# A change to a kernel

A Trainium2 kernel in raw Bass. Each change is traced through the code before it is run; then its result is given, and at the end why.

## The inputs

From the reference program:

~~~python
kernel_name = 'mk_hybrid_d1_jaxref_r8_a5a37f'
~~~

The reference program's inputs, by name, type and shape:

~~~text
L0_attn_a_x: float32 [4, 1024, 128]
L0_attn_a_cos: float32 [256, 128]
L0_attn_a_sin: float32 [256, 128]
L0_attn_a_Wq: float32 [128, 1024]
L0_attn_a_Wk: float32 [128, 3072]
L0_attn_a_Wv: float32 [128, 3072]
L0_attn_a_Wb: float32 [128, 24]
L0_attn_a_Wa: float32 [128, 8]
L0_attn_a_A_log: float32 [8]
L0_attn_a_dt_bias: float32 [8]
L0_attn_a_conv_q: float32 [1024, 4]
L0_attn_a_conv_k: float32 [3072, 4]
L0_attn_a_conv_v: float32 [3072, 4]
L0_attn_a_Wg: float32 [128, 1024]
L0_attn_a_rms_weight: float32 [128]
L0_attn_a_Wo: float32 [1024, 128]
L0_attn_b_ln_g: float32 [128]
L0_attn_b_ln_b: float32 [128]
L0_attn_b_Wx: float32 [128, 128]
L0_attn_b_Ww: float32 [128, 128]
L0_attn_b_bw: float32 [128]
L0_attn_b_Wk: float32 [128, 128]
L0_attn_b_Wv: float32 [128, 128]
L0_attn_b_Wr: float32 [128, 128]
L0_attn_b_Wo: float32 [128, 128]
L0_ffn_router_W: float32 [128, 15]
L0_ffn_router_b: float32 [15]
L0_ffn_sW1: float32 [128, 128]
L0_ffn_sb1: float32 [128]
L0_ffn_sW2: float32 [128, 128]
L0_ffn_sb2: float32 [128]
L0_ffn_eW1: float32 [15, 128, 128]
L0_ffn_eb1: float32 [15, 128]
L0_ffn_eW2: float32 [15, 128, 128]
L0_ffn_eb2: float32 [15, 128]
~~~

## The kernel

This version passes the check below. Parts that the changes do not touch are left out, as marked.

~~~python
import math
from contextlib import ExitStack
import numpy as np
import concourse.bass as bass
from concourse import mybir
F32 = mybir.dt.float32
BF16 = mybir.dt.bfloat16
ALU = mybir.AluOpType
ACT = mybir.ActivationFunctionType
AX = mybir.AxisListType
B, T, D = 4, 1024, 128
NTOK = B * T
NH, NHH, TAPS = 8, 3, 4
TC = 32
R = NHH * TC
NCC = 2
SPAN = NCC * TC
U = B * NCC
KSTEPS = T // SPAN
PAD = TAPS - 1
HU = U // 2
TILE = 512
NT = NTOK // TILE
E_N, TOPK = 15, 3
# ... lines 25 to 31 stand in the diff
    c = {
        "c_ident": np.eye(128, dtype=np.float32),
# ... lines 34 to 40 stand in the diff
    }
    a = np.arange(128)
    s, t = a[:, None] % 32, np.arange(32)[None, :]
    bm = [(s == t).astype(np.float32)]
    for l in range(5):
        h = 1 << l
        bm.append(((s // (2 * h) == t // (2 * h)) & (s // h < t // h)).astype(np.float32))
# ... lines 48 to 50 left out
def semaphores(nc, ctx):
    held = []
    def sem(name):
        held.append(nc.alloc_semaphore(name))
        return held[-1]
    def end():
        nc.clear_and_free_semaphores(held)
# ... lines 58 to 96 stand in the diff
        xo = ctx.enter_context(nc.sbuf_tensor("xout", [128, NTOK // 128, D], F32))
        ps = [ctx.enter_context(nc.psum_tensor(f"st{i}", [128, TILE], F32)) for i in range(4)]
        turned, kept, stored = (new_sem(n) for n in ("st_turned", "st_kept", "st_stored"))
        block = ctx.enter_context(nc.Block())
        dst = g.dram["out"].rearrange("b t d -> (b t) d").rearrange("(j p) d -> p j d", p=128)
        @block.tensor
        def _(pe):
            for i in range(NT):
                if i >= 4:
                    pe.wait_ge(kept, i - 3)
                for a in range(4):
                    o = TILE * (i % 2) + 128 * a
                    last = nc.tensor.transpose(ps[i % 4][:, 128 * a:128 * a + 128], g.xT[:, i // 2, o:o + 128], g.ident[:, :])
                last.then_inc(turned, 1)
        @block.scalar
        def _(act):
            for i in range(NT):
                act.wait_ge(turned, i + 1)
                nc.scalar.activation(xo[:, 4 * i:4 * i + 4, :], ps[i % 4][:, :].rearrange("p (a d) -> p a d", a=4), ACT.Copy).then_inc(kept, 1)
        @block.sync
        def _(sp):
            for q in range(4):
                sp.wait_ge(kept, 2 * q + 2)
                sp.dma_start(dst[:, 8 * q:8 * q + 8, :], xo[:, 8 * q:8 * q + 8, :]).then_inc(stored, 16)
            sp.wait_ge(stored, 64)
def layernorm(nc, g, tag, src, affine=None, fetch=None, fetched=None):
    QUARTER = TILE // 4
    EPS = 1e-5
    root_scale, root_bias = (1.0, EPS) if affine is None else (1.0 + EPS, EPS * EPS)
    with ExitStack() as ctx:
        new_sem = semaphores(nc, ctx)
        sb = lambda n, s: ctx.enter_context(nc.sbuf_tensor(tag + n, s, F32))
        pb = lambda n: [ctx.enter_context(nc.psum_tensor(f"{tag}{n}{i}", [128, TILE], F32)) for i in range(2)]
        cen, var, rep = pb("cen"), pb("var"), pb("rep")
        xc = sb("xc", [128, 4, TILE])
        sq = sb("sq", [128, 2, TILE])
        rs = sb("rs", [128, 4, QUARTER])
        eps = sb("eps", [128, 1])
        centred, squared, copied, varied, rooted, inverted, spread, scaled, normed, eps_ready = (
            new_sem(tag + n) for n in ("centred", "squared", "copied", "varied", "rooted", "inverted", "spread", "scaled", "normed", "eps_ready"))
        block = ctx.enter_context(nc.Block())
        if fetch is not None:
            @block.sync
            def _(sp):
                fetch(sp)
        @block.tensor
        def _(pe):
            def centre(i):
                if i >= 2:
                    pe.wait_ge(copied, i - 1)
                nc.tensor.matmul(cen[i % 2][:, :], g.centre[:, :], src(i), start=True, stop=True).then_inc(centred, 1)
# ... lines 148 to 171 left out
        def _(act):
            def take(i):
                act.wait_ge(centred, i + 1)
                if i >= 2:
                    act.wait_ge(varied, i - 1)
                nc.scalar.activation(sq[:, i % 2, :], cen[i % 2][:, :], ACT.Square).then_inc(squared, 1)
                if i >= 4:
                    act.wait_ge(scaled, i - 3)
                nc.scalar.activation(xc[:, i % 4, :], cen[i % 2][:, :], ACT.Copy).then_inc(copied, 1)
            def root(i):
                act.wait_ge(varied, i + 1)
                if i >= 4:
                    act.wait_ge(spread, i - 3)
                nc.scalar.activation(rs[:, i % 4, :], var[i % 2][:, 0:QUARTER], ACT.Sqrt, scale=root_scale, bias=eps[:, :]).then_inc(rooted, 1)
            act.wait_ge(eps_ready, 1)
            take(0)
            take(1)
            for i in range(NT):
                root(i)
                if i + 2 < NT:
                    take(i + 2)
        @block.vector
        def _(dve):
            def invert(i):
                dve.wait_ge(rooted, i + 1)
                nc.vector.reciprocal(rs[:, i % 4, :], rs[:, i % 4, :]).then_inc(inverted, 1)
            def norm(i):
                dve.wait_ge(spread, i + 1)
                dve.wait_ge(copied, i + 1)
                dst = g.xn[:, i // 2, PAD + TILE * (i % 2):PAD + TILE * (i % 2 + 1)]
                if affine is None:
                    nc.vector.tensor_tensor(dst, rep[i % 2][:, :], xc[:, i % 4, :], ALU.mult).then_inc(scaled, 1)
                else:
                    nc.vector.tensor_tensor(xc[:, i % 4, :], rep[i % 2][:, :], xc[:, i % 4, :], ALU.mult).then_inc(normed, 1)
                    dve.wait_ge(normed, i + 1)
                    nc.vector.tensor_scalar(dst, xc[:, i % 4, :], affine[0], affine[1], ALU.mult, ALU.add).then_inc(scaled, 1)
            nc.vector.memset(eps[:, :], root_bias).then_inc(eps_ready, 1)
            invert(0)
            if fetched is not None:
                dve.wait_ge(*fetched)
            for i in range(NT):
                if i + 1 < NT:
                    invert(i + 1)
                norm(i)
# ... lines 216 to 249 stand in the diff
                sp.dma_start(bd[:, :, NC * b:NC * (b + 1)], bsig[TC * b:TC * (b + 1), :, :]).then_inc(b_out, 16)
            sp.wait_ge(b_out, 16 * B)
# ... lines 252 to 347 stand in the diff
    NQ = NS // GROUP
    BACK = 2 * GROUP + 3
    RING = BACK + 5
    SETS = 4
    BLK = R // NHH
    with ExitStack() as ctx:
# ... lines 354 to 361 stand in the diff
        kq = two("kq", [128, U, 128])
        kqgA = two("kqgA", [128, U, 128])
        conv_k, conv_v = sb("conv_k", [128, 4, B, SPAN]), sb("conv_v", [128, NHH, B, SPAN])
# ... lines 365 to 367 left out
        recA = two("recA", [128, U * 128 + U * TC])
# ... lines 369 to 372 left out
        At, X = two("At", [R, BLK, BLK]), two("X", [R, BLK, BLK])
# ... lines 374 to 376 left out
        apkB, Dd = two("apkB", [64, U, 64]), two("Dd", [64, U, 64])
        Yf = two("Yf", [R, U, R])
        Zt = sb("Zt", [R, U, 64])
# ... lines 380 to 382 left out
        S, Sg = two("S", [128, B, 128]), sb("Sg", [128, B, 128])
# ... lines 384 to 388 left out
        pb = lambda n, s: ctx.enter_context(nc.psum_tensor(n, s, F32))
        PP, TG = [pb(f"PP{i}", [128, TILE]) for i in range(2)], pb("TG", [128, U, 128])
# ... lines 391 to 398 left out
        ev = new_sem
        per_c = lambda n: [ev(f"{n}{c}") for c in range(NCC)]
# ... lines 401 to 403 left out
        ktr_mm, ksum_ev, kr_ev, gram_mm, ap_ev, vtr_mm, vr_ev = (per_c(n) for n in ("ktr_mm", "ksum_ready", "kr_ready", "gram_mm", "ap_ready", "vtr_mm", "vr_ready"))
        ss_ev, rinv_ev, step_ev, es_ev, rk_ev = (ev(n) for n in ("ss_ready", "rinv_ready", "step_ready", "es_ready", "rk_ready"))
        zm_mm, zev_ev, wm_mm, w12_ev, m3_mm, yev_ev = (ev(n) for n in ("zm_mm", "z_ready", "wm_mm", "w12_ready", "m3_mm", "y_ready"))
        ks_mm, rhs_ev, w_mm, wev_ev, sr_mm, o_mm, sg_ev, sup_ev, mo_ev = (
            per_c(n) for n in ("ks_mm", "rhs_ready", "w_mm", "w_ready", "s_mm", "o_mm", "sg_ready", "state_ready", "osum_ready"))
        fs_ev, fo_ev, osb_ev, ot_mm, og_ev, out_mm, acc_ev = (ev(n) for n in ("osum_eps_ready", "oscale_ready", "o_ready", "ot_mm", "og_ready", "out_mm", "acc_ready"))
        tm_ev, sub_ev, xinit_ev, xt_ev = (ev(n) for n in ("tm_ready", "sub_ready", "x_zeroed", "xt_ready"))
# ... lines 411 to 417 stand in the diff
            return 0 <= n < NS
        def last_of(n):
            return min(n, NS - 1)
        def slot(n):
            return (n // KSTEPS) % SETS * KSTEPS + n % KSTEPS
# ... lines 423 to 429 left out
        def half(t, hf):
# ... lines 431 to 434 left out
        COST = [0.4 + 0.0041 * (BLK - 1 - j) * (j + 1) for j in range(BLK - 1)]
# ... lines 436 to 442 left out
        def sub_steps(k, spot):
            cells, at = GROUP * SPOTS, k * SPOTS + spot
            total, acc, found = sum(COST), 0.0, []
            for j, c in enumerate(COST):
                if min(cells - 1, int(acc / total * cells)) == at:
                    found.append(j)
                acc += c
            return found
# ... lines 451 to 467 stand in the diff
                need(sp, vsilu_ev, KSTEPS * (h - 1) - 1)
                need(sp, out_mm, KSTEPS * (h - 1) - 1)
                sp.dma_start(wv[h % 2][:, :, :], cols("Wv", 3, h)).then_inc(ld_wv[h % 2], 16)
                sp.dma_start(tv[h % 2][:, :, :], taps("conv_v", h)).then_inc(ld_wv[h % 2], 16)
                sp.dma_start(wg[h % 2][:, :], g.dram["Wg"][:, 128 * h:128 * (h + 1)]).then_inc(ld_wv[h % 2], 16)
                sp.dma_start(wo[h % 2][:, :], g.dram["Wo"][128 * h:128 * (h + 1), :]).then_inc(ld_wv[h % 2], 16)
            def dec_load(N):
                if not live(N):
                    return
# ... lines 477 to 483 stand in the diff
                    return
                need(sp, kqg_ev, N)
                sp.dma_start(kqg_d[slot(N)], kqgA[N % 2][:, :, :].rearrange("p u x -> p (u x)")).then_inc(st_kqg[N % 2], 16)
# ... lines 487 to 523 left out
            def y_load(N):
# ... lines 525 to 529 left out
                for b in range(NHH):
                    o = slice(BLK * b, BLK * (b + 1))
                    sp.dma_start(Yf[N % 2][o, :, o], y_d[q, lanes(N, b)].rearrange("u c r -> c u r")).then_inc(ld_y[N % 2], 16)
# ... lines 533 to 540 left out
            def x_store(q, k):
# ... lines 542 to 544 left out
                sp.dma_start(x_d[q], X[q % 2][:, :, :]).then_inc(st_x[q % 2], 16)
                need(sp, xt_ev, q)
                sp.dma_start(y_d[q], At[q % 2][:, :, :]).then_inc(st_y[q % 2], 16)
            def weights(n, k):
                if k == 8:
# ... lines 550 to 556 stand in the diff
                x_store(*group_at(f, 2 * GROUP + 1))
                rec_load(c)
                da_load(c + 1)
                weights(*divmod(f, KSTEPS))
# ... lines 561 to 566 left out
        def _(pool):
            def x_zero(q, k):
# ... lines 569 to 573 left out
                nc.gpsimd.memset(X[q % 2][:, :, :], 0.0).then_inc(xinit_ev, 1)
# ... lines 575 to 612 left out
            def rk_(N):
# ... lines 614 to 617 left out
                nc.gpsimd.tensor_tensor(rk[:, N % RING, :], ss[0:R, :], g.half[0:R, :], ALU.pow).then_inc(rk_ev, 1)
            def subst(q, k, spots):
                if q is None:
                    return
                for j in (j for spot in spots for j in sub_steps(k, spot)):
# ... lines 623 to 627 left out
                    rows, cols = BLK - 1 - j, j + 1
                    sh = [R, rows, cols]
                    t = tmp[:, 0:rows * cols].rearrange("p (r c) -> p r c", r=rows)
                    nc.gpsimd.tensor_tensor(t, At[q % 2][:, j, j + 1:].unsqueeze(2).broadcast_to(sh), X[q % 2][:, j, 0:cols].unsqueeze(1).broadcast_to(sh), ALU.mult).then_inc(tm_ev, 1)
# ... lines 632 to 637 stand in the diff
                fo_(r - 1)
                kqg(f - 1)
# ... lines 640 to 645 left out
        def _(act):
# ... lines 647 to 678 left out
            def tap0(N, name):
# ... lines 680 to 682 left out
                src = PP[i % 2][:, 0:B * (PAD + SPAN)].rearrange("p (b t) -> p b t", b=B)
# ... lines 684 to 778 left out
        def _(dve):
# ... lines 780 to 828 left out
            def tap_of(N, name, j):
                i, x = TILES[name], N // KSTEPS % 2
                src = PP[i % 2][:, 0:B * (PAD + SPAN)].rearrange("p (b t) -> p b t", b=B)
# ... lines 832 to 851 left out
            def ap(N, hf):
                if not live(N):
                    return
                need(dve, gram_mm[hf], N)
                if N >= 2:
                    dve.wait_ge(st_ap[N % 2], 4 * uses(N - 2))
                nc.vector.tensor_tensor(half(apkA[N % 2][:, :, :], hf).rearrange("p u (t i) -> p u t i", i=NHH),
                                        gram_bank(N, hf)[0:R, :, 0:R].rearrange("p u (t i) -> p u t i", i=NHH),
                                        half(es[:, :, :], hf).unsqueeze(3).broadcast_to([R, HU, TC, NHH]), ALU.mult)
                dst = half(recA[N % 2][0:R, U * 128:].rearrange("p (u n) -> p u n", n=TC), hf)
                nc.vector.tensor_tensor(dst, gram_bank(N, hf)[0:R, :, R:128], half(es[:, :, :], hf), ALU.mult).then_inc(ap_ev[hf], 1)
            def vr(N, hf):
# ... lines 864 to 867 left out
                nc.vector.tensor_tensor(half(vrow[N % 2][:, :, :], hf), half(TG[0:R, :, :], hf), half(rk[:, N % RING, :], hf).unsqueeze(2).broadcast_to([R, HU, 128]), ALU.mult).then_inc(vr_ev[hf], 1)
            def osb_(N):
# ... lines 870 to 873 left out
                nc.vector.tensor_tensor(osb[:, :, :], o_ps, fo[:, :].unsqueeze(2).broadcast_to([128, NCC, 128]), ALU.mult).then_inc(osb_ev, 1)
            def og_(N):
# ... lines 876 to 880 left out
                nc.vector.scalar_tensor_tensor(og[:, :], ot_ps, rmsw[:, :], gate[N % 2][:, :, :, :].rearrange("p c b t -> p (c b t)"), ALU.mult, ALU.mult).then_inc(og_ev, 1)
            def acc_(N):
                if not live(N):
                    return
                need(dve, out_mm, N)
# ... lines 886 to 896 stand in the diff
                tap1(c, "v0")
                osb_(r - 1)
# ... lines 899 to 933 left out
        def _(pe):
            mm = nc.tensor.matmul
# ... lines 936 to 1123 left out
def normed_mixture(nc, g, tag):
    NE = E_N + 1
    QUARTER = TILE // 4
    DEEP = 4
    GROUPS = [(0, 4), (4, 8), (8, 12), (12, E_N)]
    with ExitStack() as ctx:
        new_sem = semaphores(nc, ctx)
        sb = lambda n, s: ctx.enter_context(nc.sbuf_tensor(tag + n, s, F32))
        pb = lambda n: ctx.enter_context(nc.psum_tensor(tag + n, [128, TILE], F32))
        sem = lambda n: new_sem(tag + n)
# ... lines 1134 to 1138 left out
        sq = sb("sq", [128, 2, TILE])
        rs = sb("rs", [128, 4, QUARTER])
# ... lines 1141 to 1149 left out
        gates = [sb(f"gates{i}", [128, E_N, TILE]) for i in range(2)]
# ... lines 1151 to 1153 left out
        py = [pb(f"py{i}") for i in range(2)]
        pl, pt = pb("pl"), pb("pt")
        cen, var, rep = ph[0:2], ph[2:4], py
        centred, squared, copied, varied, rooted, inverted, spread, scaled, eps_ready = (
            sem(n) for n in ("centred", "squared", "copied", "varied", "rooted", "inverted", "spread", "scaled", "eps_ready"))
        h_mm, relu, hs_ev, y_mm = (per_e(n) for n in ("h_mm", "relu", "scaled_h", "y_mm"))
        lt_mm, lt_ev, tr_mm, mx_ev, sub_ev, exp_ev, den_ev, rden_ev, p_ev, top_ev, topf_ev, m_ev, cw_ev, ct_mm, ct_ev, acc_ev = (
            sem(n) for n in ("lt_mm", "lt_ready", "tr_mm", "max_ready", "sub_ready", "exp_ready", "den_ready", "rden_ready", "p_ready",
                             "top_ready", "top3_ready", "match_ready", "cw_ready", "ct_mm", "cwt_ready", "acc_ready"))
        zeroed, router_in, w1_in, w2_in, gates_out = (sem(n) for n in ("zeroed", "router_in", "w1_in", "w2_in", "gates_out"))
        gates_in = [[sem(f"gates_in{p}_{k}") for k in range(len(GROUPS))] for p in range(2)]
        block = ctx.enter_context(nc.Block())
# ... lines 1166 to 1169 left out
        def _(sp):
            sp.wait_ge(zeroed, 1)
            sp.dma_start(rw[:, 0:E_N], d["router_W"], allow_slow_non_contiguous=True).then_inc(router_in, 16)
            sp.dma_start(rb[0:E_N, :], d["router_b"].unsqueeze(1), allow_slow_non_contiguous=True).then_inc(router_in, 16)
            sp.dma_start(w1[:, 0:E_N, :], d["eW1"].rearrange("e d h -> d e h")).then_inc(w1_in, 16)
            sp.dma_start(w1[:, E_N, :], d["sW1"]).then_inc(w1_in, 16)
            sp.dma_start(b1[:, 0:E_N], d["eb1"].rearrange("e h -> h e"), allow_slow_non_contiguous=True).then_inc(w1_in, 16)
            sp.dma_start(b1[:, E_N:NE], d["sb1"].unsqueeze(1), allow_slow_non_contiguous=True).then_inc(w1_in, 16)
            sp.dma_start(w2[:, 0:E_N, :], d["eW2"].rearrange("e d h -> d e h")).then_inc(w2_in, 16)
            sp.dma_start(w2[:, E_N, :], d["sW2"]).then_inc(w2_in, 16)
            sp.dma_start(b2[0:E_N, :], d["eb2"]).then_inc(w2_in, 16)
            sp.dma_start(b2[E_N:NE, :], d["sb2"].unsqueeze(0)).then_inc(w2_in, 16)
            for n in range(NT):
                sp.wait_ge(ct_ev, n + 1)
                sp.dma_start(gates_d[n % 2], cwt[n % 2][0:E_N, :]).then_inc(gates_out, 16)
                sp.wait_ge(gates_out, 16 * (n + 1))
                need(sp, hs_ev[E_N - 1], n - 2)
                for k, (a, b) in enumerate(GROUPS):
                    sp.dma_start(gates[n % 2][:, a:b, :], gates_d[n % 2, a:b].partition_broadcast(128)).then_inc(gates_in[n % 2][k], 16)
# ... lines 1189 to 1191 left out
            def centre(i):
                need(pe, copied, i - 2)
                mm(cen[i % 2][:, :], g.centre[:, :], x_of(i), start=True, stop=True).then_inc(centred, 1)
# ... lines 1195 to 1319 left out
            def norm(i):
                dve.wait_ge(spread, i + 1)
                dve.wait_ge(copied, i + 1)
                nc.vector.tensor_tensor(xn_of(i), rep[i % 2][:, :], xc[:, i % 4, :], ALU.mult).then_inc(scaled, 1)
# ... lines 1324 to 1399 left out
def decay_attention(nc, g):
    NG = NTOK // 128
    NGB = NG // B
    LV = 7
    MASKED = 6
    with ExitStack() as ctx:
        new_sem = semaphores(nc, ctx)
        sb = lambda n, s: ctx.enter_context(nc.sbuf_tensor("b_" + n, s, F32))
        sem = lambda n: new_sem("b_" + n)
# ... lines 1409 to 1416 left out
        loaded, gain_in = sem("loaded"), sem("gain_in")
# ... lines 1418 to 1420 left out
        def fetch(sp):
            sp.dma_start(gain[:, 0:1], d["b_ln_g"].unsqueeze(1)).then_inc(gain_in, 16)
            sp.dma_start(gain[:, 1:2], d["b_ln_b"].unsqueeze(1)).then_inc(gain_in, 16)
            for dst, src in loads:
                sp.dma_start(dst, src).then_inc(loaded, 16)
        layernorm(nc, g, "ln2", lambda i: g.xT[:, i // 2, TILE * (i % 2):TILE * (i % 2 + 1)],
                  affine=(gain[:, 0:1], gain[:, 1:2]), fetch=fetch, fetched=(gain_in, 32))
        P = sb("P", [128, NG, 2, 128])
        kBr = sb("kBr", [128, NG, 128])
        z1 = sb("z1", [128, 2, TILE])
        S = sb("S", [128, 2, B, 128])
        uS = sb("uS", [128, 2, B, 128])
        oT = sb("oT", [128, 2, B, 128])
        pair = [ctx.enter_context(nc.psum_tensor(f"b_pair{i}", [128, 2, TILE], F32)) for i in range(4)]
        bank = [pair[i // 2][:, i % 2, :] for i in range(8)]
        mm = nc.tensor.matmul
        zx, zx_ev, z_mm, f_ev, k_mm, k_ev, r_mm, r_ev, v_mm, v_ev, nb_ev = (
            sem(n) for n in ("zx", "zx_ready", "z_mm", "f_ready", "k_mm", "k_ready", "r_mm", "r_ready", "v_mm", "v_ready", "neg_bias"))
        p_mm, p_ev, far_ev, up_ev, t_ev, cleared, spread_ev = (
            sem(n) for n in ("p_mm", "p_ready", "far_ready", "up_ready", "rk_updated", "p_cleared", "p_spread"))
        kt_mm, kt_ev, u_mm, u_ev, s_ev, a_mm, o_ev, y_mm, y_ev, z_ev = (
            sem(n) for n in ("kt_mm", "kt_ready", "u_mm", "u_ready", "s_ready", "a_mm", "o_ready", "y_mm", "y_ready", "s_zero"))
# ... lines 1443 to 1446 left out
        before = {n: max((m for m in range(n) if pair_of(m) == pair_of(n)), default=None) for n in range(NP)}
        far_no = {key: NEAR + i for i, key in enumerate(FAR)}
        block = ctx.enter_context(nc.Block())
# ... lines 1450 to 1464 left out
        for kind, x in steps():
# ... lines 1466 to 1468 left out
        def _(pe):
# ... lines 1470 to 1510 left out
            def far(l, b):
# ... lines 1512 to 1514 left out
                H = 1 << (l - 1)
# ... lines 1516 to 1570 left out
        def _(act):
# ... lines 1572 to 1579 left out
            def far(l, b):
                n = far_no[l, b]
                H = 1 << (l - 1)
                act.wait_ge(p_mm, n + 1)
                for c in range(0, 128, 2 * H):
                    src = pair[pair_of(n)][c:c + H, :, 0:H * NGB].rearrange("p h (q t) -> p h q t", t=H)
                    dst = P[c:c + H, b * NGB:(b + 1) * NGB, :, c + H:c + 2 * H].rearrange("p q h t -> p h q t")
# ... lines 1587 to 1612 left out
        def _(pool):
            nc.gpsimd.memset(P[:, :, :, :], 0.0).then_inc(cleared, 1)
        @block.vector
        def _(dve):
# ... lines 1617 to 1621 left out
            def near(l, b):
                n = near_no[l, b]
                dve.wait_ge(p_mm, n + 1)
                dst = Pc[:, b * NGB:(b + 1) * NGB, :, :].rearrange("p q h t -> p h q t")
                src = pair[pair_of(n)][:, :, 0:32 * NGB].rearrange("p h (q t) -> p h q t", t=32)
# ... lines 1627 to 1663 left out
            def add(n):
# ... lines 1665 to 1667 left out
            for n in range(NGB):
                if n + 1 < NGB:
# ... lines 1670 to 1678 left out
                    last.then_inc(s_ev, 1)
# ... lines 1680 to 1685 left out
def build(nc, dram, phases="abcd"):
    with ExitStack() as ctx:
        sb = lambda n, s, dt=F32: ctx.enter_context(nc.sbuf_tensor(n, s, dt))
        g = Shared()
        g.dram = dram
        g.xT = sb("xT", [128, B, T])
        g.xn = sb("xn", [128, B, PAD + T])
        g.ident = sb("ident", [128, 128])
# ... lines 1694 to 1728 stand in the diff
        normed_mixture(nc, g, "f2")
        store_rows(nc, g)
def kernel(**inputs):
# ... lines 1732 to 1734 left out
    arrays, dram = {}, {}
    named = [(s, np.ascontiguousarray(inputs[n])) for s, n in INS] + list(constants().items())
    for name, a in named:
        arrays[f"in_{name}_dram"] = a
        dram[name] = nc.dram_tensor(f"in_{name}_dram", a.shape, mybir.dt.from_np(a.dtype), kind="ExternalInput").ap()
    dram["out"] = nc.dram_tensor("out_0_dram", (B, T, D), F32, kind="ExternalOutput").ap()
# ... lines 1741 to 1743 left out
~~~

## The check

Each version is built for the chip and then run in the instruction-level simulator with its race detector on. The run must end, and the outputs must be finite and agree with the reference within bounds. A version can fail by a data race, a semaphore race, a deadlock, NaN or inf, wrong values, a read of memory that it has not written, or a refusal by the build. The simulator fills memory that was never written with NaN and refuses most reads of bytes that still belong to an earlier tile.

## Change 1, to the kernel above

~~~diff
--- before.py
+++ after.py
@@ -25,7 +25,6 @@
 class Shared:
     dram = head = next = None
 def constants():
-    t = np.arange(R) // NHH
     j = np.arange(TC)
     blocks = np.kron(np.eye(B), np.ones((TC, TC)))
     upto = (j[:, None] <= j[None, :]).astype(np.float32)
@@ -34,7 +33,6 @@
         "c_mean": np.full((128, 128), 1.0 / D, np.float32),
         "c_centre": (np.eye(128) - 1.0 / D).astype(np.float32),
         "c_pick": (np.arange(128)[:, None, None] == 32 * np.arange(4)[None, :, None]).repeat(128, 2).astype(np.float32),
-        "c_tri": (j[None, :] >= t[:, None]).astype(np.float32),
         "c_upto4": np.tile(upto, (B, 1)),
         "c_upto_bd": (blocks * np.tile(upto, (B, B))).astype(np.float32),
         "c_after_bd": (blocks * np.tile(1 - upto, (B, B))).astype(np.float32),
@@ -58,39 +56,6 @@
         nc.all_engine_barrier()
     ctx.callback(end)
     return sem
-def load_rows(nc, g):
-    with ExitStack() as ctx:
-        new_sem = semaphores(nc, ctx)
-        xin = ctx.enter_context(nc.sbuf_tensor("xin", [128, NTOK // 128, D], F32))
-        ps = [ctx.enter_context(nc.psum_tensor(f"ld{i}", [128, TILE], F32)) for i in range(4)]
-        loaded, cst, turned, kept = (new_sem(n) for n in ("ld_x", "ld_cst", "ld_turned", "ld_kept"))
-        block = ctx.enter_context(nc.Block())
-        src = g.dram["x"].rearrange("b t d -> (b t) d").rearrange("(j p) d -> p j d", p=128)
-        @block.sync
-        def _(sp):
-            n = 0
-            for name, dst in g.const_loads:
-                sp.dma_start(dst, g.dram[name]).then_inc(cst, 16)
-                n += 16
-            sp.wait_ge(cst, n)
-            for q in range(4):
-                sp.dma_start(xin[:, 8 * q:8 * q + 8, :], src[:, 8 * q:8 * q + 8, :]).then_inc(loaded, 16)
-                sp.wait_ge(loaded, 16 * (q + 1))
-        @block.tensor
-        def _(pe):
-            pe.wait_ge(cst, 16 * len(g.const_loads))
-            for i in range(NT):
-                pe.wait_ge(loaded, 16 * (i // 2 + 1))
-                if i >= 4:
-                    pe.wait_ge(kept, i - 3)
-                for a in range(4):
-                    last = nc.tensor.transpose(ps[i % 4][:, 128 * a:128 * a + 128], xin[:, 4 * i + a, :], g.ident[:, :])
-                last.then_inc(turned, 1)
-        @block.scalar
-        def _(act):
-            for i in range(NT):
-                act.wait_ge(turned, i + 1)
-                nc.scalar.activation(g.xT[:, i // 2, TILE * (i % 2):TILE * (i % 2 + 1)], ps[i % 4][:, :], ACT.Copy).then_inc(kept, 1)
 def store_rows(nc, g):
     with ExitStack() as ctx:
         new_sem = semaphores(nc, ctx)
@@ -216,34 +181,59 @@
 def need(eng, sem, n):
     if n >= 0:
         eng.wait_ge(sem, n + 1)
-def decay_tables(nc, g):
+def prologue(nc, g, fetch):
+    NC = T // TC
+    QB = NTOK // 128 // B
     with ExitStack() as ctx:
         new_sem = semaphores(nc, ctx)
-        sb = lambda n, s: ctx.enter_context(nc.sbuf_tensor(n, s, F32))
-        NC = T // TC
+        sb = lambda n, s: ctx.enter_context(nc.sbuf_tensor("p_" + n, s, F32))
+        sem = lambda n: new_sem("p_" + n)
+        xin, xh, sq = (sb(n, [128, NTOK // 128, D]) for n in ("xin", "xh", "sq"))
+        nm, var, rs = (sb(n, [128, NTOK // 128]) for n in ("nm", "var", "rs"))
+        mhalf = sb("mhalf", [128, QB])
         wba = sb("wba", [128, 32])
         small = sb("small", [128, 3, NH])
         bsig = sb("bsig", [128, NHH * NH, NC])
-        z, m, e, s, s2, p, gt = (sb("sp_" + n, [128, NH, NC]) for n in ("z", "m", "e", "s", "s2", "p", "gt"))
+        z, e, s, s2, p, gt = (sb(n, [128, NH, NC]) for n in ("z", "e", "s", "s2", "p", "gt"))
         upto4, upto_bd, after_bd = sb("upto4", [128, TC]), sb("upto_bd", [128, 128]), sb("after_bd", [128, 128])
         gx = sb("gx", [128, 2, 128])
         gm = sb("gm", [128, 2, NC, TC])
         ex = sb("ex", [128, NH, NC * TC])
-        GA = ctx.enter_context(nc.psum_tensor("ga", [128, NC, 32], F32))
-        GE = [ctx.enter_context(nc.psum_tensor(f"ge{i}", [128, 2, TILE], F32)) for i in range(2)]
-        GD = ctx.enter_context(nc.psum_tensor("gd", [128, 2, 128], F32))
-        w_in, mm, sig_ev, b2_ev, b_out, b_in, al_ev, chain, ex_sp, gt_ev, gd_mm, gx_ev, gm_ev, e_mm, e_ev, mask_ev, t_out, a_out = (
-            new_sem("dt_" + n) for n in ("w", "mm", "sig", "beta", "beta_out", "beta_in", "alog", "chain", "exp", "gt", "gd_mm", "gx", "gm", "e_mm", "e_exp", "masked", "out", "act_out"))
+        pair = [ctx.enter_context(nc.psum_tensor(f"p_pair{i}", [128, 2, TILE], F32)) for i in range(2)]
+        GA = ctx.enter_context(nc.psum_tensor("p_ga", [128, NC, 32], F32))
+        GD = ctx.enter_context(nc.psum_tensor("p_gd", [128, 2, 128], F32))
+        RAW, HAT = pair
+        GE = pair
+        ld_id, cst, w_in = sem("ld_ident"), sem("ld_const"), sem("ld_weights")
+        ld_x = [sem(f"ld_x{q}") for q in range(B)]
+        preset, sum_ev, nm_ev, cent_ev, sq_ev, ve_ev, rs_ev, hat_ev = (
+            sem(n) for n in ("preset", "sum", "mean", "centred", "squared", "var_eps", "root", "normed"))
+        raw_mm, x_ev, hat_mm, xn_ev, ga_mm = (sem(n) for n in ("raw_mm", "x_ready", "hat_mm", "xn_ready", "ga_mm"))
+        z_ev, min_ev, e_ev, al_ev, nal_ev, sig_ev, b2_ev, b_out, b_in = (
+            sem(n) for n in ("z", "min", "exp", "alog", "neg_alog", "sig", "beta", "beta_out", "beta_in"))
+        se_ev, inv_ev, s_ev, s2_ev, p_ev, t_ev, gt_ev = (sem(n) for n in ("s_plus", "s_inv", "s", "s2", "p", "sp", "gt"))
+        gd_mm, gx_ev, gm_ev, ge_mm, ex_ev, mask_ev = (sem(n) for n in ("gd_mm", "gx", "gm", "ge_mm", "ex", "masked"))
         block = ctx.enter_context(nc.Block())
+        d = g.dram
+        blocks = lambda t, q: t[:, QB * q:QB * (q + 1), :]
         @block.sync
         def _(sp):
-            sp.dma_start(wba[:, 0:NHH * NH], g.dram["Wb"]).then_inc(w_in, 16)
-            sp.dma_start(wba[:, NHH * NH:32], g.dram["Wa"]).then_inc(w_in, 16)
-            sp.dma_start(small[:, 0, :], g.dram["dt_bias"].partition_broadcast(128)).then_inc(w_in, 16)
-            sp.dma_start(small[:, 1, :], g.dram["A_log"].partition_broadcast(128)).then_inc(w_in, 16)
-            sp.dma_start(upto4[:, :], g.dram["c_upto4"]).then_inc(w_in, 16)
-            sp.dma_start(upto_bd[:, :], g.dram["c_upto_bd"]).then_inc(w_in, 16)
-            sp.dma_start(after_bd[:, :], g.dram["c_after_bd"]).then_inc(w_in, 16)
+            src = d["x"].rearrange("b t d -> (b t) d").rearrange("(j p) d -> p j d", p=128)
+            sp.dma_start(g.ident[:, :], d["c_ident"]).then_inc(ld_id, 16)
+            for q in range(B):
+                sp.dma_start(blocks(xin, q), blocks(src, q)).then_inc(ld_x[q], 16)
+            sp.dma_start(wba[:, 0:NHH * NH], d["Wb"]).then_inc(w_in, 16)
+            sp.dma_start(wba[:, NHH * NH:32], d["Wa"]).then_inc(w_in, 16)
+            sp.dma_start(small[:, 0, :], d["dt_bias"].partition_broadcast(128)).then_inc(w_in, 16)
+            sp.dma_start(small[:, 1, :], d["A_log"].partition_broadcast(128)).then_inc(w_in, 16)
+            sp.dma_start(upto4[:, :], d["c_upto4"]).then_inc(w_in, 16)
+            sp.dma_start(upto_bd[:, :], d["c_upto_bd"]).then_inc(w_in, 16)
+            sp.dma_start(after_bd[:, :], d["c_after_bd"]).then_inc(w_in, 16)
+            fetch(sp)
+            sp.dma_start(g.mean[:, :], d["c_mean"]).then_inc(cst, 16)
+            sp.dma_start(g.centre[:, :], d["c_centre"]).then_inc(cst, 16)
+            sp.dma_start(g.pick[:, :, :], d["c_pick"]).then_inc(cst, 16)
+            sp.dma_start(g.rms_in[:, :], d["rms_weight"].unsqueeze(1)).then_inc(cst, 16)
             sp.wait_ge(b2_ev, 1)
             bd = g.beta_d.rearrange("(t i) h x -> t (i h) x", i=NHH)
             for b in range(B):
@@ -252,96 +242,178 @@
             sp.dma_start(g.beta[:, :, :], g.beta_d).then_inc(b_in, 16)
             sp.wait_ge(gx_ev, 1)
             for h in range(NH):
-                sp.dma_start(g.gdec_d[h].rearrange("b (c t) -> c b t", t=TC), gx[32 * (h % 4):32 * (h % 4) + 32, h // 4, :].rearrange("c (b t) -> c b t", b=B)).then_inc(t_out, 16)
+                sp.dma_start(g.gdec_d[h].rearrange("b (c t) -> c b t", t=TC), gx[32 * (h % 4):32 * (h % 4) + 32, h // 4, :].rearrange("c (b t) -> c b t", b=B)).then_inc(g.gdec_out, 16)
             for h in range(NH):
                 sp.wait_ge(mask_ev, h + 1)
-                for b in range(0, B, 2):
-                    for i in range(NHH):
-                        sp.dma_start(g.edec_d[h].rearrange("(t i) b x -> i b t x", i=NHH)[i, b], ex[TC * b:TC * (b + 1), h, :]).then_inc(t_out, 16)
-            sp.wait_ge(t_out, 16 * (NH + NH * 2 * NHH))
+                for b in range(B):
+                    sp.dma_start(g.edec_d[h, :, :, b, :], ex[TC * b:TC * (b + 1), h, :].rearrange("t (s x) -> t s x", x=SPAN)).then_inc(g.edec_out[h], 16)
+            sp.wait_ge(g.gdec_out, 16 * NH)
+            sp.wait_ge(cst, 16 * 4)
             sp.wait_ge(b_in, 16)
         @block.tensor
         def _(pe):
+            def turn(dst, src, q, sem):
+                for a in range(2):
+                    for k in range(4):
+                        last = nc.tensor.transpose(dst[:, a, 128 * k:128 * k + 128], src[:, QB * q + 4 * a + k, :], g.ident[:, :])
+                    last.then_inc(sem, 1)
+            def raw(q):
+                pe.wait_ge(ld_x[q], 16)
+                need(pe, x_ev, 2 * q - 1)
+                turn(RAW, xin, q, raw_mm)
+            def hat(q):
+                pe.wait_ge(hat_ev, q + 1)
+                need(pe, xn_ev, 2 * q - 1)
+                turn(HAT, xh, q, hat_mm)
+            def gates(q):
+                pe.wait_ge(xn_ev, 2 * q + 2)
+                for c in range(NC):
+                    last = nc.tensor.matmul(GA[TC * q:TC * (q + 1), c, :], g.xn[:, q, PAD + TC * c:PAD + TC * (c + 1)], wba[:, :], start=True, stop=True)
+                last.then_inc(ga_mm, 1)
+            pe.wait_ge(ld_id, 16)
+            raw(0)
+            raw(1)
+            hat(0)
+            raw(2)
             pe.wait_ge(w_in, 16 * 7)
-            for c in range(NC):
-                for b in range(B):
-                    last = nc.tensor.matmul(GA[TC * b:TC * (b + 1), c, :], g.xn[:, b, PAD + TC * c:PAD + TC * (c + 1)], wba[:, :], start=True, stop=True)
-            last.then_inc(mm, 1)
+            hat(1)
+            gates(0)
+            raw(3)
+            hat(2)
+            gates(1)
+            hat(3)
+            gates(2)
+            gates(3)
             pe.wait_ge(gt_ev, 1)
             for a in range(2):
                 last = nc.tensor.matmul(GD[:, a, :], gt[:, 4 * a:4 * a + 4, :].rearrange("p h c -> p (h c)"), upto_bd[:, :], start=True, stop=True)
             last.then_inc(gd_mm, 1)
+            pe.wait_ge(x_ev, 2 * B)
             for h in range(NH):
                 pe.wait_ge(gm_ev, h + 1)
-                if h >= 2:
-                    pe.wait_ge(e_ev, h - 1)
+                need(pe, ex_ev, h - 2)
                 for a in range(2):
                     last = nc.tensor.matmul(GE[h % 2][:, a, :], after_bd[:, :], gm[:, h % 2, 16 * a:16 * (a + 1), :], start=True, stop=True)
-                last.then_inc(e_mm, 1)
+                last.then_inc(ge_mm, 1)
         @block.scalar
         def _(act):
-            act.wait_ge(chain, 1)
-            nc.scalar.activation(bsig[:, :, :].rearrange("p e c -> p c e"), GA[:, :, 0:NHH * NH], ACT.Sigmoid).then_inc(sig_ev, 1)
+            def keep_x(q):
+                for a in range(2):
+                    act.wait_ge(raw_mm, 2 * q + a + 1)
+                    nc.scalar.activation(g.xT[:, q, TILE * a:TILE * (a + 1)], RAW[:, a, :], ACT.Copy).then_inc(x_ev, 1)
+            def square(q):
+                act.wait_ge(cent_ev, q + 1)
+                for j in range(QB * q, QB * (q + 1)):
+                    last = nc.scalar.activation(sq[:, j, :], xh[:, j, :], ACT.Square, accum_out=var[:, j:j + 1])
+                last.then_inc(sq_ev, 1)
+            def keep_xn(q):
+                for a in range(2):
+                    act.wait_ge(hat_mm, 2 * q + a + 1)
+                    nc.scalar.activation(g.xn[:, q, PAD + TILE * a:PAD + TILE * (a + 1)], HAT[:, a, :], ACT.Copy).then_inc(xn_ev, 1)
+            for q in range(B):
+                keep_x(q)
+                square(q)
+                if q:
+                    keep_xn(q - 1)
+            keep_xn(B - 1)
+            act.wait_ge(min_ev, 1)
+            nc.scalar.activation(e[:, :, :], e[:, :, :], ACT.Exp).then_inc(e_ev, 1)
             act.wait_ge(w_in, 16 * 7)
             nc.scalar.activation(small[:, 2, :], small[:, 1, :], ACT.Exp).then_inc(al_ev, 1)
-            act.wait_ge(chain, 2)
-            nc.scalar.activation(e[:, :, :], e[:, :, :], ACT.Exp).then_inc(ex_sp, 1)
+            act.wait_ge(al_ev, 1)
+            nc.scalar.activation(small[:, 2, :], small[:, 2, :], ACT.Copy, scale=-1.0).then_inc(nal_ev, 1)
+            act.wait_ge(z_ev, 1)
+            nc.scalar.activation(bsig[:, :, :].rearrange("p e c -> p c e"), GA[:, :, 0:NHH * NH], ACT.Sigmoid).then_inc(sig_ev, 1)
+            act.wait_ge(sig_ev, 1)
+            nc.scalar.activation(bsig[:, :, :], bsig[:, :, :], ACT.Copy, scale=2.0).then_inc(b2_ev, 1)
             act.wait_ge(gd_mm, 1)
             nc.scalar.activation(gx[:, :, :], GD[:, :, :], ACT.Exp).then_inc(gx_ev, 1)
             for h in range(NH):
-                act.wait_ge(e_mm, h + 1)
-                for a in range(2):
-                    last = nc.scalar.activation(ex[:, h, TILE * a:TILE * (a + 1)], GE[h % 2][:, a, :], ACT.Exp)
-                last.then_inc(e_ev, 1)
-            for h in range(NH):
-                act.wait_ge(mask_ev, h + 1)
-                for b in range(1, B, 2):
-                    for i in range(NHH):
-                        nc.scalar.dma_start(g.edec_d[h].rearrange("(t i) b x -> i b t x", i=NHH)[i, b], ex[TC * b:TC * (b + 1), h, :]).then_inc(a_out, 16)
-            act.wait_ge(a_out, 16 * NH * 2 * NHH)
+                act.wait_ge(ge_mm, h + 1)
+                nc.scalar.activation(ex[:, h, :], GE[h % 2][:, :, :].rearrange("p a x -> p (a x)"), ACT.Exp).then_inc(ex_ev, 1)
         @block.gpsimd
         def _(pool):
-            def gm_of(h):
-                if h >= 2:
-                    pool.wait_ge(e_mm, h - 1)
-                nc.gpsimd.tensor_tensor(gm[:, h % 2, :, :], gt[:, h, :].unsqueeze(2).broadcast_to([128, NC, TC]),
-                                        upto4[:, :].unsqueeze(1).broadcast_to([128, NC, TC]), ALU.mult).then_inc(gm_ev, 1)
-            pool.wait_ge(gt_ev, 1)
-            for h in range(NH):
-                gm_of(h)
+            nc.gpsimd.memset(mhalf[:, :], -0.5)
+            nc.gpsimd.memset(g.xn[:, :, 0:PAD], 0.0)
+            nc.gpsimd.memset(g.half[:, :], 0.5)
+            nc.gpsimd.memset(g.minus_half[:, :], -0.5).then_inc(preset, 1)
+            pool.wait_ge(preset, 1)
+            for q in range(B):
+                pool.wait_ge(ve_ev, q + 1)
+                c = slice(QB * q, QB * (q + 1))
+                nc.gpsimd.tensor_tensor(rs[:, c], var[:, c], mhalf[:, :], ALU.pow).then_inc(rs_ev, 1)
         @block.vector
         def _(dve):
-            n = [0]
-            def link(ins):
-                n[0] += 1
-                ins.then_inc(chain, 1)
-                dve.wait_ge(chain, n[0])
+            c = lambda q: slice(QB * q, QB * (q + 1))
+            wide = lambda t, q: t[:, c(q)].unsqueeze(2).broadcast_to([128, QB, D])
+            def total(q):
+                dve.wait_ge(ld_x[q], 16)
+                nc.vector.tensor_reduce(nm[:, c(q)], blocks(xin, q), AX.X, ALU.add).then_inc(sum_ev, 1)
+            def mean(q):
+                dve.wait_ge(sum_ev, q + 1)
+                nc.vector.tensor_scalar(nm[:, c(q)], nm[:, c(q)], -1.0 / D, None, ALU.mult).then_inc(nm_ev, 1)
+            def centre(q):
+                dve.wait_ge(nm_ev, q + 1)
+                nc.vector.tensor_tensor(blocks(xh, q), blocks(xin, q), wide(nm, q), ALU.add).then_inc(cent_ev, 1)
+            def var_eps(q):
+                dve.wait_ge(sq_ev, q + 1)
+                nc.vector.tensor_scalar(var[:, c(q)], var[:, c(q)], 1.0 / D, 1e-5, ALU.mult, ALU.add).then_inc(ve_ev, 1)
+            def norm(q):
+                dve.wait_ge(rs_ev, q + 1)
+                nc.vector.tensor_tensor(blocks(xh, q), blocks(xh, q), wide(rs, q), ALU.mult).then_inc(hat_ev, 1)
+            total(0)
+            mean(0)
+            centre(0)
+            for q in range(1, B):
+                total(q)
+                mean(q)
+                var_eps(q - 1)
+                centre(q)
+                norm(q - 1)
+            var_eps(B - 1)
+            norm(B - 1)
             dve.wait_ge(w_in, 16 * 7)
-            dve.wait_ge(mm, 1)
+            dve.wait_ge(ga_mm, B)
             bias = small[:, 0, :].unsqueeze(2).broadcast_to([128, NH, NC])
-            link(nc.vector.tensor_tensor(z[:, :, :], GA[:, :, NHH * NH:32].rearrange("p c h -> p h c"), bias, ALU.add))
-            link(nc.vector.scalar_tensor_tensor(e[:, :, :], z[:, :, :], -1.0, z[:, :, :], ALU.mult, ALU.min))
-            dve.wait_ge(sig_ev, 1)
-            nc.vector.tensor_scalar(bsig[:, :, :], bsig[:, :, :], 2.0, None, ALU.mult).then_inc(b2_ev, 1)
-            link(nc.vector.tensor_scalar(m[:, :, :], z[:, :, :], 0.0, None, ALU.max))
-            dve.wait_ge(ex_sp, 1)
-            link(nc.vector.tensor_scalar(s[:, :, :], e[:, :, :], 2.0, None, ALU.add))
-            link(nc.vector.reciprocal(s[:, :, :], s[:, :, :]))
-            link(nc.vector.tensor_tensor(s[:, :, :], s[:, :, :], e[:, :, :], ALU.mult))
-            link(nc.vector.tensor_tensor(s2[:, :, :], s[:, :, :], s[:, :, :], ALU.mult))
-            link(nc.vector.tensor_scalar(p[:, :, :], s2[:, :, :], 2.0 / 17, 2.0 / 15, ALU.mult, ALU.add))
-            for c in (13, 11, 9, 7, 5, 3, 1):
-                link(nc.vector.tensor_tensor(p[:, :, :], p[:, :, :], s2[:, :, :], ALU.mult))
-                link(nc.vector.tensor_scalar(p[:, :, :], p[:, :, :], 2.0 / c, None, ALU.add))
-            link(nc.vector.tensor_tensor(p[:, :, :], p[:, :, :], s[:, :, :], ALU.mult))
-            link(nc.vector.tensor_tensor(p[:, :, :], p[:, :, :], m[:, :, :], ALU.add))
-            dve.wait_ge(al_ev, 1)
-            ea = small[:, 2, :].unsqueeze(2).broadcast_to([128, NH, NC])
-            nc.vector.scalar_tensor_tensor(gt[:, :, :], p[:, :, :], -1.0, ea, ALU.mult, ALU.mult).then_inc(gt_ev, 1)
+            nc.vector.tensor_tensor(z[:, :, :], GA[:, :, NHH * NH:32].rearrange("p c h -> p h c"), bias, ALU.add).then_inc(z_ev, 1)
+            dve.wait_ge(z_ev, 1)
+            nc.vector.scalar_tensor_tensor(e[:, :, :], z[:, :, :], -1.0, z[:, :, :], ALU.mult, ALU.min).then_inc(min_ev, 1)
+            dve.wait_ge(e_ev, 1)
+            nc.vector.tensor_scalar(s[:, :, :], e[:, :, :], 2.0, None, ALU.add).then_inc(se_ev, 1)
+            dve.wait_ge(se_ev, 1)
+            nc.vector.reciprocal(s[:, :, :], s[:, :, :]).then_inc(inv_ev, 1)
+            dve.wait_ge(inv_ev, 1)
+            nc.vector.tensor_tensor(s[:, :, :], s[:, :, :], e[:, :, :], ALU.mult).then_inc(s_ev, 1)
+            dve.wait_ge(s_ev, 1)
+            nc.vector.tensor_tensor(s2[:, :, :], s[:, :, :], s[:, :, :], ALU.mult).then_inc(s2_ev, 1)
+            dve.wait_ge(s2_ev, 1)
+            nc.vector.tensor_scalar(p[:, :, :], s2[:, :, :], 2.0 / 17, None, ALU.mult).then_inc(p_ev, 1)
+            terms = (15, 13, 11, 9, 7, 5, 3)
+            for k, n in enumerate(terms):
+                dve.wait_ge(p_ev, k + 1)
+                nc.vector.scalar_tensor_tensor(p[:, :, :], p[:, :, :], 2.0 / n, s2[:, :, :], ALU.add, ALU.mult).then_inc(p_ev, 1)
+            dve.wait_ge(p_ev, len(terms) + 1)
+            nc.vector.scalar_tensor_tensor(p[:, :, :], p[:, :, :], 2.0, s[:, :, :], ALU.add, ALU.mult).then_inc(p_ev, 1)
+            dve.wait_ge(p_ev, len(terms) + 2)
+            nc.vector.scalar_tensor_tensor(p[:, :, :], z[:, :, :], 0.0, p[:, :, :], ALU.max, ALU.add).then_inc(t_ev, 1)
+            dve.wait_ge(t_ev, 1)
+            dve.wait_ge(nal_ev, 1)
+            nc.vector.tensor_tensor(gt[:, :, :], p[:, :, :], small[:, 2, :].unsqueeze(2).broadcast_to([128, NH, NC]), ALU.mult).then_inc(gt_ev, 1)
+            upto = upto4[:, :].unsqueeze(1).broadcast_to([128, NC, TC])
+            def sums(h):
+                if h == NH:
+                    return
+                need(dve, ge_mm, h - 2)
+                nc.vector.tensor_tensor(gm[:, h % 2, :, :], gt[:, h, :].unsqueeze(2).broadcast_to([128, NC, TC]), upto, ALU.mult).then_inc(gm_ev, 1)
+            dve.wait_ge(gt_ev, 1)
+            sums(0)
+            sums(1)
             for h in range(NH):
-                dve.wait_ge(e_ev, h + 1)
+                dve.wait_ge(ex_ev, h + 1)
                 x = ex[:, h, :].rearrange("p (c t) -> p c t", t=TC)
-                nc.vector.tensor_tensor(x, x, upto4[:, :].unsqueeze(1).broadcast_to([128, NC, TC]), ALU.mult).then_inc(mask_ev, 1)
+                nc.vector.tensor_tensor(x, x, upto, ALU.mult).then_inc(mask_ev, 1)
+                if h + 2 < NH:
+                    sums(h + 2)
 def delta_attention(nc, g):
     NS = NH * KSTEPS
     GROUP = 4
@@ -354,8 +426,18 @@
         new_sem = semaphores(nc, ctx)
         sb = lambda n, s, dt=F32: ctx.enter_context(nc.sbuf_tensor(n, s, dt))
         two = lambda n, s: [sb(f"{n}{i}", s) for i in range(2)]
-        wk, wv = two("wk", [128, 4, 128]), two("wv", [128, NHH, 128])
-        tk, tv = two("tk", [128, 4, TAPS]), two("tv", [128, NHH, TAPS])
+        wk, tk = two("wk", [128, 4, 128]), two("tk", [128, 4, TAPS])
+        ld_wk = [new_sem(f"ld_wk{i}") for i in range(2)]
+        g.gdec_out, g.edec_out = new_sem("gdec_out"), [new_sem(f"edec_out{h}") for h in range(NH)]
+        cols = lambda w, n, h: g.dram[w].rearrange("d (i x c) -> x d i c", x=NH, c=128)[h]
+        taps = lambda w, h: g.dram[w].rearrange("(i x c) k -> x c i k", x=NH, c=128)[h]
+        def wk_fetch(sp, h):
+            sp.dma_start(wk[h % 2][:, 0:3, :], cols("Wk", 3, h)).then_inc(ld_wk[h % 2], 16)
+            sp.dma_start(wk[h % 2][:, 3:4, :], cols("Wq", 1, h)).then_inc(ld_wk[h % 2], 16)
+            sp.dma_start(tk[h % 2][:, 0:3, :], taps("conv_k", h)).then_inc(ld_wk[h % 2], 16)
+            sp.dma_start(tk[h % 2][:, 3:4, :], taps("conv_q", h)).then_inc(ld_wk[h % 2], 16)
+        prologue(nc, g, lambda sp: wk_fetch(sp, 0))
+        wv, tv = two("wv", [128, NHH, 128]), two("tv", [128, NHH, TAPS])
         wg, wo = two("wg", [128, 128]), two("wo", [128, 128])
         rmsw = sb("rmsw", [128, 1])
         edec, gdec = two("edec", [R, B, SPAN]), two("gdec", [128, B, SPAN])
@@ -411,7 +493,7 @@
         ld_dec, ld_kqg, ld_rec, ld_da, ld_y = (per_c(n) for n in ("ld_dec", "ld_kqg", "ld_rec", "ld_da", "ld_y"))
         st_kqg, st_rec, st_ap = (per_c(n) for n in ("st_kqg", "st_rec", "st_ap"))
         ld_at, st_x, st_y = per_c("ld_at"), per_c("st_x"), per_c("st_y")
-        ld_wk, ld_wv = per_c("ld_wk"), per_c("ld_wv")
+        ld_wv = per_c("ld_wv")
         preset_ev, rms_ev = ev("preset"), ev("rms_ready")
         block = ctx.enter_context(nc.Block())
         def live(n):
@@ -451,17 +533,12 @@
         NF = NS + BACK + 3
         @block.sync
         def _(sp):
-            cols = lambda w, n, h: g.dram[w].rearrange("d (i x c) -> x d i c", x=NH, c=128)[h]
-            taps = lambda w, h: g.dram[w].rearrange("(i x c) k -> x c i k", x=NH, c=128)[h]
             def wk_load(h):
                 if not 0 <= h < NH:
                     return
                 need(sp, ksilu_ev, KSTEPS * (h - 1) - 1)
                 need(sp, qsilu_ev, KSTEPS * (h - 1) - 1)
-                sp.dma_start(wk[h % 2][:, 0:3, :], cols("Wk", 3, h)).then_inc(ld_wk[h % 2], 16)
-                sp.dma_start(wk[h % 2][:, 3:4, :], cols("Wq", 1, h)).then_inc(ld_wk[h % 2], 16)
-                sp.dma_start(tk[h % 2][:, 0:3, :], taps("conv_k", h)).then_inc(ld_wk[h % 2], 16)
-                sp.dma_start(tk[h % 2][:, 3:4, :], taps("conv_q", h)).then_inc(ld_wk[h % 2], 16)
+                wk_fetch(sp, h)
             def wv_load(h):
                 if not 0 <= h < NH:
                     return
@@ -477,7 +554,10 @@
                 h, s = divmod(N, KSTEPS)
                 need(sp, es_ev, N - 2)
                 need(sp, gend_ev, N - 2)
-                sp.dma_start(edec[N % 2][:, :, :], g.edec_d[h, :, :, SPAN * s:SPAN * (s + 1)]).then_inc(ld_dec[N % 2], 16)
+                if s == 0:
+                    sp.wait_ge(g.edec_out[h], 16 * B)
+                src = g.edec_d[h, :, s, :, :].rearrange("t b x -> t (b x)").unsqueeze(1).broadcast_to([TC, NHH, B * SPAN])
+                sp.dma_start(edec[N % 2][:, :, :].rearrange("p b x -> p (b x)"), src).then_inc(ld_dec[N % 2], 16)
                 sp.dma_start(gdec[N % 2][:, :, :], g.gdec_d[h, :, SPAN * s:SPAN * (s + 1)].partition_broadcast(128)).then_inc(ld_dec[N % 2], 16)
             def kqg_store(N):
                 if not live(N):
@@ -550,7 +630,6 @@
                     wk_load(n + 1)
                 if k == 2:
                     wv_load(n)
-            wk_load(0)
             for f in range(NF):
                 r, c = f - BACK - 1, f - BACK
                 at_load(*group_at(f, GROUP + 1))
@@ -632,6 +711,9 @@
                     need(pool, tm_ev, n)
                     x = X[q % 2][:, j + 1:, 0:cols]
                     nc.gpsimd.tensor_tensor(x, x, t, ALU.subtract).then_inc(sub_ev, 1)
+            for t in (Zt, Yf[0], Yf[1], Dd[0], Dd[1]):
+                nc.gpsimd.memset(t[:, :, :], 0.0)
+            nc.gpsimd.memset(S[0][:, :, :], 0.0).then_inc(preset_ev, 1)
             for f in range(NF):
                 r, c = f - BACK - 1, f - BACK
                 x_zero(*group_at(f, 3))
@@ -886,11 +968,7 @@
                 o = N % KSTEPS * SPAN
                 x = g.xT[:, :, o:o + SPAN].rearrange("p b (c t) -> p c b t", t=TC)
                 nc.vector.tensor_tensor(x, SD[:, 0:256].rearrange("p (c b t) -> p c b t", c=NCC, b=B), x, ALU.add).then_inc(acc_ev, 1)
-            dve.wait_ge(g.rms_sem, 16)
             nc.vector.tensor_scalar(rmsw[:, :], g.rms_in[:, :], math.sqrt(128.0), None, ALU.mult).then_inc(rms_ev, 1)
-            for t in (Zt, Yf[0], Yf[1], Dd[0], Dd[1]):
-                nc.vector.memset(t[:, :, :], 0.0)
-            nc.vector.memset(S[0][:, :, :], 0.0).then_inc(preset_ev, 1)
             dve.wait_ge(rms_ev, 1)
             for f in range(NF):
                 r, c = f - BACK - 1, f - BACK
@@ -1694,35 +1772,15 @@
         g.mean = sb("mean", [128, 128])
         g.centre = sb("centre", [128, 128])
         g.pick = sb("pick", [128, 4, 128])
-        g.ones = sb("ones", [128, 1])
         g.half = sb("half", [128, U])
         g.minus_half = sb("minus_half", [128, NCC])
-        zeroed = ctx.enter_context(nc.semaphore("zeroed"))
-        g.rms_sem = ctx.enter_context(nc.semaphore("rms_in"))
         with ExitStack() as a:
             sa = lambda n, s: a.enter_context(nc.sbuf_tensor(n, s, F32))
-            g.tri = sa("tri", [R, TC])
             g.beta = sa("beta", [R, NH, NTOK // TC])
             g.rms_in = sa("rms_w", [128, 1])
             g.beta_d = nc.dram_tensor("beta_d", (R, NH, NTOK // TC), F32, kind="Internal").ap()
             g.gdec_d = nc.dram_tensor("gdec_d", (NH, B, T), F32, kind="Internal").ap()
-            g.edec_d = nc.dram_tensor("edec_d", (NH, R, B, T), F32, kind="Internal").ap()
-            g.const_loads = [("c_ident", g.ident[:, :]), ("c_mean", g.mean[:, :]), ("c_centre", g.centre[:, :]), ("c_pick", g.pick[:, :, :]), ("c_tri", g.tri[:, :])]
-            load_rows(nc, g)
-            with nc.Block() as b:
-                @b.vector
-                def _(dve):
-                    nc.vector.memset(g.xn[:, :, 0:PAD], 0.0)
-                    nc.vector.memset(g.half[:, :], 0.5)
-                    nc.vector.memset(g.minus_half[:, :], -0.5)
-                    nc.vector.memset(g.ones[:, :], 1.0).then_inc(zeroed, 1)
-                    dve.wait_ge(zeroed, 1)
-                @b.sync
-                def _(sp):
-                    sp.dma_start(g.rms_in[:, :], dram["rms_weight"].unsqueeze(1)).then_inc(g.rms_sem, 16)
-                    sp.wait_ge(g.rms_sem, 16)
-            layernorm(nc, g, "ln0", lambda i: g.xT[:, i // 2, TILE * (i % 2):TILE * (i % 2 + 1)])
-            decay_tables(nc, g)
+            g.edec_d = nc.dram_tensor("edec_d", (NH, TC, KSTEPS, B, SPAN), F32, kind="Internal").ap()
             delta_attention(nc, g)
         normed_mixture(nc, g, "f1")
         decay_attention(nc, g)
~~~

### Trace

1. Hunks in order:
 - `t` and `c_tri` leave `constants()`, and `load_rows` goes.
 - `decay_tables` becomes `prologue`, with buffers xin, xh, sq, nm, var, rs, bsig, z to gt, gm, ex and PSUM `pair`, `GA`, `GD`.
 - `delta_attention` creates wk, tk, `ld_wk`, `g.gdec_out` and `g.edec_out[h]` before it calls `prologue`. wv, tv and the rest come after.
 - `wk_load` calls `wk_fetch`, and head 0 is loaded from the prologue.
 - `dec_load` waits on `edec_out` and repeats three lanes from a smaller `edec_d`.
 - The memsets of Zt, Yf, Dd and S[0] move from Vector to Pool, and the `rms_sem` wait goes.
 - `build` loses ones, tri, zeroed, the block of memsets and the `ln0` layernorm.

2. PSUM in the prologue. `pair` takes 2 x 4 KiB, `GA` 4 KiB and `GD` one bank, so 7 of 8 banks. `raw(q)` waits for `x_ev >= 2q` and each q gives two increments, so q=1 waits for 2 and q=3 for 6. `hat(q)` does the same with `xn_ev`. GE reuses both pairs: `pe.wait_ge(x_ev, 2 * B)` covers RAW, and `gates(3)` has waited for `xn_ev >= 8`, which covers HAT. GE at h waits for `ex_ev >= h-1`: h=2 waits for 1, h=7 for 6. Vector reads GA after `ga_mm >= 4`, and Scalar reads it after `z_ev`, so those two reads never share a bank at once.

3. Can the four queues block each other? PE runs raw0, raw1, hat0, raw2. hat0 needs `hat_ev` 1, which Vector gives at q=1 after `sq_ev` 1 and `rs_ev` 1; Scalar squares q=0 before it needs raw1. Middle: hat1 needs norm(1), in Vector's q=2 pass after centre(2), while Scalar's keep_x(2) needs raw2, already issued. Last: raw3, hat2, gates1, then hat3 needs norm(3) after square(3), and Scalar reaches square(3) with raw3 done. `hat(3)` needs `xn_ev >= 6`, from keep_xn(2), which needs only hat2. No cycle. In the gate part, sums(2) waits for `ge_mm >= 1` after mask 0; sums(7) waits for 6 after mask 5.

4. Values. `nm` is -sum/D, xh is x+nm, and `var_eps` gives sum/D+1e-5 before the power -0.5. `pow` on Pool already occurs in `rk_`. The series starts as (2/17)s2, runs seven steps of (p+2/n)*s2 down to 3, then (p+2)*s. `max(z,0)+p` is softplus, and `small[:,2]` is the negated exponential. Signs match the old code. The in-place updates each follow a wait on their producer. The new `edec_d` holds t rows; reading t with three repeats gives row 3t+i, the former `(t i)` order. The source is [32,3,256] against [96,256], with equal element counts; no printed line shows a shape rule being broken.

5. Moved memsets on Pool. Are consumers on Vector or in DMA ordered after them? The lines that wait on `preset_ev` are left out. The memsets precede every later Pool instruction, and `kqg(...)` and the substitution run on Pool; the stores of X, At and kqgA follow those. The visible chains to Yf and the state pass through Pool work. The exact waits for Zt, Dd and S are not printed, so nothing is claimed against them.

6. Constants. mean, centre, pick and rms_in finish under `sp.wait_ge(cst, 16 * 4)`. ident is waited by PE through `ld_id`. half, minus_half and the xn pad are memset before `preset` rises, before the block ends. The load of wk[0] may be in flight when the block ends, but wk and `ld_wk` belong to the outer function, so neither is released.

7. Lifetime of `ex`. It is created with the prologue's `ctx`. Sync issues, for each h, four copies `sp.dma_start(g.edec_d[h, :, :, b, :], ex[...])` that increment `g.edec_out[h]`. The old block ended with waits on `t_out` and `a_out`, covering all of them. The new ending is `gdec_out`, `cst`, `b_in`. Is one of these a substitute? They count other DMAs, all issued before these copies, and the Trainium skill's DMA page states that completion is not FIFO per issuing engine and that only the full semaphore count means the data landed. So none orders the reads of `ex`. The engine barrier at the end does not name DMA completions.

8. Who reuses those bytes? Relative to the end of tk, `ex` starts at 49152 (xin, xh, sq) + 384 + 32 + 128 + 96 + 3072 + 6144 + 128 + 512 + 512 + 1024 + 8192 = 69376 and ends at 102144. The delta buffers start at the same base if allocation is by stack. Printed ones before apkB: wv, tv, wg, wo, about 5.1 KiB; edec and gdec 4; kq and kqgA 16; conv 7; recA 10; At and X 16, giving about 58 KiB. apkB and Dd add 8, Yf 6, Zt 2, S and Sg 6, reaching about 80 KiB. Omitted declarations only push these higher. So buffers written early in delta plausibly fall inside `ex`.

9. First writes in delta. Pool starts with `nc.gpsimd.memset(t[:, :, :], 0.0)` for Zt, Yf and Dd, with no wait on `edec_out`. The first wait on it is in `dec_load` on Sync, for head 0 only; heads 1 to 7 are waited at N=16 and later. The h=7 copies are issued just before the block ends, when `gdec_out`, `cst` and `b_in` are probably complete already. The reads of `ex` and the new writes therefore have no ordering edge.

10. Weighing. The prologue's arithmetic, banks and queue order close. The `edec_out` completion is carried past the release of its source buffer, and this is independent of data values. The doubt is whether the block's end also drains DMAs and where the unseen buffers fall. The forecast is a data race between the DMA reads of `ex` and early writes of the delta phase.

Verdict before the run: it fails with a data race (chance of passing: 36 in 100).

### Result

The version read memory that it had not written, or went out of bounds.

~~~text
RuntimeError: Attempt to read data for sbuf tensor p_ex (id: 41) accessed memory that's potentially conflicting with
  - Zt (line 427, 
~~~

## Trying a fix

Steps 7 to 9 found this fault. In the message, `p_ex` (id 41) is the `ex` whose stores outlive the prologue, and `Zt` (line 427) is a new owner of its bytes; the text is cut after that. Sync must wait for all eight `g.edec_out[h]` before the block ends.

~~~diff
--- before.py
+++ after.py
@@ -249,4 +249,6 @@
                     sp.dma_start(g.edec_d[h, :, :, b, :], ex[TC * b:TC * (b + 1), h, :].rearrange("t (s x) -> t s x", x=SPAN)).then_inc(g.edec_out[h], 16)
             sp.wait_ge(g.gdec_out, 16 * NH)
+            for h in range(NH):
+                sp.wait_ge(g.edec_out[h], 16 * B)
             sp.wait_ge(cst, 16 * 4)
             sp.wait_ge(b_in, 16)
~~~

Each head issues B = 4 stores of 16, so every wait for 64 is reachable and covers all reads of `ex` before its bytes are released. The semaphores belong to the outer function, keep their counts, and still satisfy `dec_load`. No space is added. The remaining risk is a hidden second fault: the memsets moved to Pool have consumers in lines left out, whose waits on `preset_ev` cannot be checked. Chance of passing: 84 in 100.

The patched version passed the check.

The run confirms the missing waits: with them the check passes, though the patched version was not run on a chip. The patch cures the fault, and no second one showed. It gives up the overlap of the last `ex` stores with the start of the delta phase. "Sync must wait" is too strong: keeping `ex` in the outer scope, as `wk` is, is another place to mend, at a cost in space.

## Why change 1 failed

The deciding rule comes from the code and the check's text: a buffer is released with its stack, so copies that read it have to finish before a later tensor takes its bytes. Before the change, the block's final waits on `t_out` and `a_out` gave that protection.

The result on a chip could also be wrong (not run). The Trainium skill's DMA page says only the full completion count shows that a DMA's data has landed, so the memset could put zeros into `edec_d`.

The trace in hindsight. Steps 7 to 9 reached the cause, and the patched version bears them out. The offsets recount correctly: `ex` at 69376 to 102144, and `Zt` at about 72 KiB before the omitted declarations.

Step 10 is the step that failed. It ended with "The forecast is a data race" and never weighed a data race against a refused memory read. The check's own text says the simulator refuses reads on grounds of which tile owns the bytes, and steps 7 to 9 had described a conflict of ownership. The category followed from the released allocation together with `Zt` having already written its bytes when a copy read them, as the message shows.

Step 10 also left open "whether the block's end also drains DMAs". The explicit final waits in the passing kernel, on `t_out` and `a_out`, pointed to code that must wait for its own copies, and the message confirms that copies outlived the block.

The runs showed no second fault. The doubt in step 5 about the moved memsets did not turn into a failure.

To carry over. When a completion wait is moved out of a function into a later block, check that the buffer which the DMA reads is allocated in a scope that outlives that wait. If it is not, and a later tensor can take its bytes with nothing that orders the DMA before it, expect a data race or, where the later tensor has already written the bytes when the DMA reads them, the simulator's refusal of that read.
